# A change to a kernel

A Trainium2 kernel in Tile for eight cores. Each change is traced through the code before it is run; then its result is given, and at the end why.

## The inputs

From the reference program:

~~~python
kernel_name = 'mk_adj_preln_d4_adj_r2_586047'
~~~

The reference program's inputs, by name, type and shape, before any split over the cores:

~~~text
x: bfloat16 [4096, 128]
adj: bfloat16 [4096, 4096]
L0_gnn_weight: bfloat16 [128, 128]
L0_gnn_bias: bfloat16 [128]
L1_gnn_W: bfloat16 [128, 128]
L1_gnn_b: bfloat16 [128]
L2_gnn_W_in: bfloat16 [128, 128]
L2_gnn_W_out: bfloat16 [128, 128]
L3_gnn_W1: bfloat16 [128, 128]
L3_gnn_b1: bfloat16 [128]
L3_gnn_W2: bfloat16 [128, 128]
L3_gnn_b2: bfloat16 [128]
~~~

## The kernel

This version passes the check below. Parts that the changes do not touch are left out, as marked.

~~~python
import math
from contextlib import ExitStack
import numpy as np
import concourse.bass as bass
import concourse.tile as tile
from concourse import mybir
F32 = mybir.dt.float32
BF16 = mybir.dt.bfloat16
U32 = mybir.dt.uint32
ALU = mybir.AluOpType
ACT = mybir.ActivationFunctionType
AX = mybir.AxisListType
N_CORES = 8
N = 4096
F = 128
R = N // N_CORES
H = 2
T = 2
KT = N // 128
HR = R // H
MAXNORM = 1.0 - 0.004
ART_MAX = 0.5 * math.log((1.0 + MAXNORM) / (1.0 - MAXNORM))
ONE_MINUS = float(np.float32(1.0 - 1e-7))
MIN_NORM2 = 1e-30
SMALL = 1e-3
LN_SHIFT = 36
U16 = mybir.dt.uint16
LNEXP = "natural_log_exp_and_others"
def input_shard_spec():
    return {"x": (("core_a", "core_b", "hbm"), None)}
def kernel(tc, ins, outs):
# ... lines 32 to 34 left out
    hd_dram = nc.dram_tensor("hd_table", [N, F], BF16)
    V, S, G, PE = nc.vector, nc.scalar, nc.gpsimd, nc.tensor
    with ExitStack() as st:
        st.enter_context(tc.manual_schedule(engines={mybir.EngineType.PE}))
        const = st.enter_context(tc.tile_pool(name="const", bufs=1))
        big = st.enter_context(tc.tile_pool(name="big", bufs=1))
        gat = st.enter_context(tc.tile_pool(name="gat", bufs=1))
        small = st.enter_context(tc.tile_pool(name="small", bufs=1))
        psum_cm = ExitStack()
        ps = psum_cm.enter_context(tc.tile_pool(name="ps", bufs=1, space=bass.MemoryType.PSUM))
        early = ExitStack()
        work = early.enter_context(tc.tile_pool(name="work", bufs=1))
        gearly = early.enter_context(tc.tile_pool(name="gearly", bufs=1))
        pid = nc.sync.partition_id()
        def acc_tile(cols, name):
            return ps.tile([128, cols], F32, name=name, tag="acc", bufs=3)
        def sm_tile(shape, dt, name):
            return ps.tile(shape, dt, name=name, tag="sm", bufs=3)
        def nosync(later, earlier):
            tc.add_manual_dep(
                later.ins, earlier.ins.name,
                mybir.DependencyInfo(mybir.DependencyClass.NoSync, mybir.DependencyReason.DATA), reason="table order",
            )
        xs = [const.tile([128, T, F], F32, name=f"xs{h}") for h in range(H)]
        x_bf = const.tile([128, H, T, F], BF16, name="x_bf")
# ... lines 60 to 64 left out
        for name in ("L0_gnn_weight", "L1_gnn_W", "L2_gnn_W_in", "L2_gnn_W_out", "L3_gnn_W1", "L3_gnn_W2"):
            w[name] = const.tile([128, F], BF16, name="w_" + name)
        S.dma_start(out=w["L0_gnn_weight"][:], in_=ins["L0_gnn_weight"][:, :])
        bias_b = const.tile([128, F], BF16, name="bias_b")
        S.dma_start(out=bias_b[:], in_=ins["L0_gnn_bias"][:].partition_broadcast(128))
        bias_c = const.tile([128, 1], BF16, name="bias_c")
        S.dma_start(out=bias_c[:], in_=ins["L0_gnn_bias"][:].unsqueeze(1))
        S.preload_act_table_set(LNEXP)
        stage_cm = tc.tile_pool(name="stage", bufs=1)
        stage = stage_cm.__enter__()
        a_nat = [stage.tile([128, H, T, 1024], BF16, name=f"a_nat{c}") for c in range(4)]
# ... lines 76 to 83 left out
        b_l1 = const.tile([1, T, F], BF16, name="b_l1")
        for t in range(T):
            nc.sync.dma_start(out=b_l1[:, t], in_=ins["L1_gnn_b"][:].unsqueeze(0))
        b1c = const.tile([128, 1], BF16, name="b1c")
        nc.sync.dma_start(out=b1c[:], in_=ins["L3_gnn_b1"][:].unsqueeze(1))
        b2_b = const.tile([128, F], BF16, name="b2_b")
        nc.sync.dma_start(out=b2_b[:], in_=ins["L3_gnn_b2"][:].partition_broadcast(128))
        ident = const.tile([128, 128], BF16, name="ident")
        ones_t = const.tile([128, 128], BF16, name="ones_t")
        wide = const.tile([128, 512], BF16, name="wide")
# ... lines 94 to 98 left out
        def column(value, name, parts=128, cols=1):
            c = const.tile([parts, cols], F32, name=name)
            G.memset(c[:], value)
            return c
# ... lines 103 to 105 left out
        mask16 = const.tile([128, 16], BF16, name="mask16")
        HT = H * T
        aT = big.tile([128, N_CORES, H, T, R], BF16, name="aT")
        def pair(pool, shape, dt, name):
            return [pool.tile(shape, dt, name=f"{name}{h}") for h in range(H)]
        GS = [128, N_CORES, T, F]
        g_xt, g_h1 = pair(gearly, GS, BF16, "g_xt"), pair(gearly, GS, BF16, "g_h1")
        g_x1, g_h2 = pair(gearly, GS, BF16, "g_x1"), pair(gearly, GS, BF16, "g_h2")
        g_hd, g_u, g_out = pair(gat, GS, BF16, "g_hd"), pair(gat, GS, BF16, "g_u"), pair(gat, GS, BF16, "g_out")
        g_z = pair(gat, [128, N_CORES, HR], BF16, "g_z")
        g_sq = pair(gat, [128, N_CORES, HR], BF16, "g_sq")
        for h in range(H):
            V.memset(g_sq[h][:], 0.0)
        g_rho = gat.tile([128, N_CORES, H, HR], BF16, name="g_rho")
        MS = [128, T, F]
        m_xt, m_h1, m_x1 = pair(gat, MS, BF16, "m_xt"), pair(gat, MS, BF16, "m_h1"), pair(gat, MS, BF16, "m_x1")
        m_h2, m_hd, m_u = pair(gat, MS, BF16, "m_h2"), pair(gat, MS, BF16, "m_hd"), pair(gat, MS, BF16, "m_u")
        m_out = pair(gat, MS, BF16, "m_out")
        m_z, m_sq = pair(gat, [128, HR], BF16, "m_z"), pair(gat, [3, HR], BF16, "m_sq")
        m_rho = pair(gat, [128, HR], BF16, "m_rho")
        m_cs = gat.tile([128, N_CORES, HT], F32, name="m_cs")
        g_cs = gat.tile([128, N_CORES, HT], F32, name="g_cs")
        hd_view = [hd_dram[:, :].rearrange("(r h p t) f -> h p r t f", r=N_CORES, h=H, t=T)[h] for h in range(H)]
        dests = [b[:] for g in (g_xt, g_h1, g_x1, g_h2, g_hd, g_u, g_out, g_z) for b in g] + hd_view
        dests += [g_rho[:, :, h] for h in range(H)] + [g_sq[h][0:3] for h in range(H)] + [g_cs[:]]
# ... lines 131 to 133 left out
        free_sems = list(cc.sems)
        def gather(dst, src, pattern, how="repeat"):
            s = free_sems.pop(0)
            inc = cc.remote_dma_broadcast_einops(dst, src, remote_sem=s, **{how: pattern})
            cc.wait_inc(s, inc, acquire=[dst])
        PTF = "R p t f -> S p R t f"
        PF = "R p f -> S p R f"
        def sm(name, cols):
            return small.tile([128, cols], F32, name=name)
        def vts(o, i, s1, op0, s2=None, op1=None):
            if op1 is None:
                return V.tensor_scalar(out=o, in0=i, scalar1=s1, scalar2=None, op0=op0)
            return V.tensor_scalar(out=o, in0=i, scalar1=s1, scalar2=s2, op0=op0, op1=op1)
        def power(dst, src, e, bias=0.0):
            first = S.activation(dst, src, ACT.Ln, bias=bias)
            return first, S.activation(dst, dst, ACT.Exp, scale=e)
        def ln_norm2(dst, src):
            return S.activation(dst, src, ACT.Ln, scale=float(2.0**LN_SHIFT))
        def norm_of(dst, lnv):
            return S.activation(dst, lnv, ACT.Exp, scale=0.5, bias=half_dn[:])
        def inv_norm_of(dst, lnv):
            return S.activation(dst, lnv, ACT.Exp, scale=-0.5, bias=half_up[:])
        def layernorm_relu(dst, h, name, rscale=None, src=None):
            src = xs[h][:] if src is None else src
            bn = work.tile([128, T, 6], F32, name="bn" + name)
            mv = work.tile([128, T, 2], F32, name="mv" + name)
            rstd = work.tile([128, T], F32, name="rstd" + name)
            nb = work.tile([128, T], F32, name="nb" + name)
            for t in range(T):
                V.bn_stats(out=bn[:, t], in_=src[:, t])
            for t in range(T):
                V.bn_aggr(out=mv[:, t], in_=bn[:, t])
            ends = power(rstd[:], mv[:, :, 1], -0.5, bias=eps5[:])
            if rscale is not None:
                V.tensor_mul(rstd[:], rstd[:], rscale)
            V.scalar_tensor_tensor(out=nb[:], in0=mv[:, :, 0], scalar=-1.0, in1=rstd[:], op0=ALU.mult, op1=ALU.mult)
            S.activation(dst[:, 0], src[:, 0], ACT.Relu, bias=nb[:, 0:1], scale=rstd[:, 0:1])
            nrm = work.tile([128, F], BF16, name="nrm" + name)
            vts(nrm[:], src[:, 1], rstd[:, 1:2], ALU.mult, nb[:, 1:2], ALU.add)
            vts(dst[:, 1], nrm[:], 0.0, ALU.max)
            return ends
        def row_cols(rh):
            return lambda r, h, t: aT[:, r, h, t, rh * HR : (rh + 1) * HR]
        def half_pass(acc, g, rh, first=False, last=False, lo=0, hi=N_CORES * T):
            gt, h = g
            for i in range(lo, hi):
                r, t = divmod(i, T)
                PE.matmul(
                    acc, lhsT=gt[:, r, t], rhs=row_cols(rh)(r, h, t), start=first and i == 0,
                    stop=last and i == N_CORES * T - 1,
                )
        def both_halves(accs, g, h, first):
            ms = []
            for r in range(N_CORES):
                for t in range(T):
                    for rh in range(H):
                        ms.append(
                            PE.matmul(
                                accs[rh][:], lhsT=g[:, r, t], rhs=row_cols(rh)(r, h, t), start=first and r + t == 0,
                                stop=False,
                            )
                        )
            return ms[0]
        def big_pass(g, name, finish):
            accs = [acc_tile(HR, f"{name}{rh}") for rh in range(H)]
            both_halves(accs, g[0], 0, True)
            half_pass(accs[0][:], (g[1], 1), 0, last=True)
            half_pass(accs[1][:], (g[1], 1), 1, hi=8)
            finish(0, accs[0])
            half_pass(accs[1][:], (g[1], 1), 1, lo=8, last=True)
            finish(1, accs[1])
        def keep_warm(n):
            wt = acc_tile(512, f"warm{len(warmed)}")
            warmed.append(wt)
            for _ in range(n):
                PE.matmul(wt[:], lhsT=ones_t[:], rhs=wide[:], start=True, stop=True)
        warmed = []
# ... lines 211 to 215 left out
        def tanh_over(dst, q, name, cols):
            e, rq = sm("te_" + name, cols), sm("tr_" + name, cols)
            S.activation(e[:], q, ACT.Exp, scale=-2.0)
            V.reciprocal(rq[:], q)
            vts(e[:], e[:], 1.0, ALU.add)
            V.reciprocal(e[:], e[:])
            vts(e[:], e[:], 2.0, ALU.mult, -1.0, ALU.add)
            V.scalar_tensor_tensor(out=dst, in0=e[:], scalar=MAXNORM, in1=rq[:], op0=ALU.min, op1=ALU.mult)
# ... lines 224 to 226 left out
        w0T = const.tile([128, F], BF16, name="w0T")
# ... lines 228 to 230 left out
        hT = work.tile([128, HT, 128], BF16, name="hT")
# ... lines 232 to 239 left out
        bsq = small.tile([128, F], F32, name="bsq")
# ... lines 241 to 246 left out
        hb = const.tile([128, F], F32, name="hb")
        vts(hb[:], bias_b[:], run[:], ALU.mult)
        hbc = const.tile([128, 1], BF16, name="hbc")
# ... lines 250 to 254 left out
        def transpose_rows(r):
            sv = a_nat[r // 2][:, :, :, (r % 2) * R : (r % 2 + 1) * R].rearrange("p i j (h k s) -> p (i j) h k s", h=H, s=T)
            for h in range(H):
                tag, bufs = ("pt", 2) if len(n_pt) % 4 < 2 else ("acc", 3)
                n_pt.append(h)
                pt = ps.tile([128, T, HT, 128], BF16, name="pt", tag=tag, bufs=bufs)
# ... lines 261 to 276 left out
        wb = small.tile([128, 1], BF16, name="wb")
# ... lines 278 to 283 left out
        def two_artanh_over(dst, q, clip, name):
            qq, l1, l2 = sm("qq_" + name, HT), sm("l1_" + name, HT), sm("l2_" + name, HT)
            vts(l2[:], q, SMALL, ALU.max, clip, ALU.min)
            S.activation(l1[:], l2[:], ACT.Ln, bias=1.0, scale=1.0)
            S.activation(l2[:], l2[:], ACT.Ln, bias=1.0, scale=-1.0)
            vts(qq[:], q, SMALL, ALU.max)
            V.reciprocal(qq[:], qq[:])
            V.tensor_sub(l1[:], l1[:], l2[:])
            V.tensor_mul(dst, l1[:], qq[:])
        def norm(dst, n2):
            vts(n2, n2, MIN_NORM2, ALU.max)
            ln_norm2(dst, n2)
            norm_of(dst, dst)
        kap, n2h, nh, n2m, nm = sm("kap", HT), sm("n2h", HT), sm("nh", HT), sm("n2m", HT), sm("nm", HT)
        junk = work.tile([128, F], F32, name="junk")
# ... lines 299 to 318 left out
        V.scalar_tensor_tensor(out=den[:], in0=x2[:], scalar=y2[:], in1=den[:], op0=ALU.mult, op1=ALU.add)
# ... lines 320 to 323 left out
        V.scalar_tensor_tensor(out=q1[:], in0=q2[:], scalar=2.0, in1=q1[:], op0=ALU.mult, op1=ALU.add)
        V.tensor_mul(q1[:], q1[:], ca[:])
        V.scalar_tensor_tensor(out=q1[:], in0=q3[:], scalar=y2[:], in1=q1[:], op0=ALU.mult, op1=ALU.add)
# ... lines 327 to 341 left out
        tmp = work.tile([128, HT, F], F32, name="tmp")
# ... lines 343 to 354 left out
        a_col = early.enter_context(tc.tile_pool(name="acol", bufs=1)).tile(
            [128, N_CORES, H, T, R], BF16, name="a_col"
        )
        def load_cols(rs_, after):
            for r in rs_:
                for h in range(H):
                    lo = r * R + h * HR
                    d = nc.sync.dma_start(
                        out=a_col[:, r, h], in_=adj[lo : lo + HR, bass.ds(pid * R, R)].rearrange("(p t) c -> p t c", t=T)
                    )
                    tc.add_manual_dep(
                        d.ins, after.ins.name,
                        mybir.DependencyInfo(mybir.DependencyClass.Sync, mybir.DependencyReason.DATA),
                        reason="after the gather",
                    )
        sq_rows = const.tile([128, 128], BF16, name="sq_rows")
# ... lines 371 to 374 left out
        eps10 = column(1e-10, "eps10")
        mh_row = column(-0.5, "mh_row", cols=3)
        nsel1, nsel2 = column(-1.0, "nsel1", 3), column(-1.0, "nsel2", 3)
# ... lines 378 to 381 left out
        rsum_ps = ps.tile([128, 512], F32, name="rsum_ps", tag="pt", bufs=2)
        def sums(dst, src, lo, hi):
            for k in range(lo, hi):
                r, h, t = k // 4, (k // 2) % 2, k % 2
                PE.matmul(dst[:], lhsT=ones_t[:], rhs=src[:, r, h, t], start=(k == 0), stop=(k == KT - 1))
        last_lnexp = []
        def finish_l0(h, acc):
            sT = work.tile([128, HR], BF16, name=f"sT{h}")
            S.copy(sT[:], acc[:])
            rT = work.tile([128, HR], BF16, name=f"rT{h}")
            vts(rT[:], sT[:], 0.0, ALU.max)
            s2 = work.tile([128, HR], BF16, name=f"s2{h}")
            V.tensor_tensor(out=s2[:], in0=sT[:], in1=sT[:], op=ALU.mult)
            r2 = work.tile([128, HR], BF16, name=f"r2{h}")
# ... lines 396 to 421 left out
        accs = [acc_tile(HR, f"s_acc{rh}") for rh in range(H)]
# ... lines 423 to 430 left out
        def l1_bias(name):
            zz = [sm_tile([128, T, F], F32, f"zz{name}{h}") for h in range(H)]
            for h in range(H):
                PE.matmul(
                    zz[h][:].rearrange("p t f -> p (t f)"), lhsT=ones_t[0:1, :], rhs=b_l1[:].rearrange("o t f -> o (t f)"),
                    start=True, stop=False,
                )
            return zz
        def l1_half(zz, acc, h, name):
            nT = work.tile([128, HR], BF16, name=f"nT{name}{h}")
            V.tensor_copy(nT[:], acc[:])
            for t in range(T):
                PE.matmul(zz[h][:, t], lhsT=nT[:, t * 128 : (t + 1) * 128], rhs=w["L1_gnn_W"][:], start=False, stop=(t == T - 1))
# ... lines 444 to 448 left out
        def finish_l1a(h, acc):
            l1_half(zza, acc, h, "a")
            silus.append(S.activation(m_x1[h][:], zza[h][:], ACT.Silu))
            gather(g_x1[h][:], m_x1[h][:], PTF)
        big_pass(g_h1, "n_acc", finish_l1a)
        zzb = l1_bias("b")
        sl = pair(work, [128, T, F], F32, "sl")
        def finish_l1b(h, acc):
            l1_half(zzb, acc, h, "b")
            silus.append(S.activation(sl[h][:], zzb[h][:], ACT.Silu))
# ... lines 459 to 469 left out
        rsum_b = const.tile([1, 512], F32, name="rsum_b")
        V.tensor_copy(rsum_b[:], rsum_ps[0:1, :])
        d_b = const.tile([128, 512], F32, name="d_b")
        for i in power(d_b[:], rsum_ps[:], -0.5):
            nosync(i, to_lnexp)
        deg = const.tile([128, 2 * HT], F32, name="deg")
        V.tensor_reduce(out=deg[:, HT:], in_=g_cs[:].rearrange("p r k -> p k r"), op=ALU.add, axis=AX.X)
# ... lines 477 to 492 left out
        d_nat = const.tile([128, HT], F32, name="d_nat")
        for i in power(d_nat[:], deg[:, 0:HT], -0.5):
            nosync(i, to_lnexp)
        rdeg = const.tile([128, 2 * HT], F32, name="rdeg")
# ... lines 497 to 499 left out
        rd_nat = const.tile([128, HT], F32, name="rd_nat")
        V.reciprocal(rd_nat[:], d_nat[:])
        oT = work.tile([128, 512], BF16, name="oT")
# ... lines 503 to 506 left out
        def l2_add(h, src, i0):
            for t in range(T):
                i = i0 + h * T + t
                last = V.scalar_tensor_tensor(
                    out=xs[h][:, t], in0=src[:, t], scalar=rdeg[:, i : i + 1], in1=xs[h][:, t], op0=ALU.mult, op1=ALU.add
                )
            return last
# ... lines 514 to 522 left out
        for h in range(H):
# ... lines 524 to 531 left out
            gather(g_hd[h][:], m_hd[h][:], PTF)
# ... lines 533 to 536 left out
        work = st.enter_context(tc.tile_pool(name="work2", bufs=1))
        vpool = st.enter_context(tc.tile_pool(name="vpool", bufs=1))
        NCH, NBUF = 4, 3
        pk = [[vpool.tile([128, 4, HR], U32, name=f"pk{b}_{c}") for c in range(NCH)] for b in range(NBUF)]
# ... lines 541 to 544 left out
        xb = [work.tile([128, T, F], F32, name=f"xb{h}") for h in range(H)]
        for h in range(H):
            G.tensor_tensor(out=xb[h][:], in0=xs[h][:], in1=b2_b[:].unsqueeze(1).to_broadcast([128, T, F]), op=ALU.add)
        idx16 = [const.tile([128, 4 * T + 1], U16, name=f"idx16_{h}") for h in range(H)]
        for h in range(H):
            G.memset(idx16[h][:, 4 * T :], 0)
# ... lines 551 to 553 left out
        b1f = const.tile([128, 1], F32, name="b1f")
        G.tensor_copy(b1f[:], b1c[:])
        own_sq = [const.tile([128, T], F32, name=f"own_sq{h}") for h in range(H)]
        def finish_l3(h, acc):
            yT = work.tile([128, HR], BF16, name=f"yT{h}")
            V.tensor_tensor(out=yT[:], in0=acc[:], in1=d_b[:, h * HR : (h + 1) * HR], op=ALU.mult)
            zT_ps = sm_tile([128, HR], F32, f"zT_ps{h}")
            PE.matmul(zT_ps[:], lhsT=w["L3_gnn_W1"][:], rhs=yT[:], start=True, stop=True)
            z1 = work.tile([128, HR], F32, name=f"z1{h}")
            S.activation(z1[:], zT_ps[:], ACT.Identity, bias=b1f[:])
            z1v = z1[:].rearrange("f (t p) -> f t p", t=T)
            V.scalar_tensor_tensor(
                out=m_z[h][:].rearrange("f (p t) -> f t p", t=T), in0=z1v, scalar=0.1, in1=z1v, op0=ALU.mult, op1=ALU.max
            )
            gather(g_z[h][:], m_z[h][:], PF)
        sq_ps = [None] * H
        def square_rows(h):
            zsq = work.tile([128, HR], F32, name=f"zsq{h}")
            S.activation(zsq[:], m_z[h][:], ACT.Square)
            sq_ps[h] = sm_tile([3, HR], F32, f"sq_ps{h}")
            PE.matmul(sq_ps[h][:], lhsT=mh_row[:], rhs=zsq[:], start=True, stop=True)
        accs = [acc_tile(HR, f"y_acc{rh}") for rh in range(H)]
        both_halves(accs, g_hd[0], 0, True)
        half_pass(accs[0][:], (g_hd[1], 1), 0, last=True)
        half_pass(accs[1][:], (g_hd[1], 1), 1, hi=5)
        finish_l3(0, accs[0])
        half_pass(accs[1][:], (g_hd[1], 1), 1, lo=5, last=True)
        keep_warm(1)
        square_rows(0)
        finish_l3(1, accs[1])
        keep_warm(3)
        square_rows(1)
        keep_warm(4)
        def near(e, o, i):
            return S.copy(o, i) if e else V.tensor_copy(o, i)
        for h in range(H):
            hi = work.tile([3, HR], BF16, name=f"hi{h}")
            left = work.tile([3, HR], F32, name=f"left{h}")
            near(h, hi[:], sq_ps[h][:])
            V.scalar_tensor_tensor(out=left[:], in0=hi[:], scalar=nsel1[:], in1=sq_ps[h][:], op0=ALU.mult, op1=ALU.add)
            near(h, hi[:], left[:])
            V.scalar_tensor_tensor(out=m_sq[h][:], in0=hi[:], scalar=nsel2[:], in1=left[:], op0=ALU.mult, op1=ALU.add)
            gather(g_sq[h][0:3], m_sq[h][:], PF)
        psum_cm.close()
        ps2 = st.enter_context(tc.tile_pool(name="ps2", bufs=1, space=bass.MemoryType.PSUM))
        def own_squares(h):
            own_ps = ps2.tile([128, T], F32, name=f"own_ps{h}", tag="x", bufs=2)
            for t in range(T):
                PE.matmul(
                    own_ps[:, t : t + 1], lhsT=m_sq[h][:].rearrange("o (p t) -> o t p", t=T)[:, t], rhs=ones_t[0:3, 0:1],
                    start=True, stop=True,
                )
            vts(own_sq[h][:], own_ps[:], 1.0 + 2.0**-21, ALU.mult)
        def keep_warm2(n):
            wt = ps2.tile([128, 512], F32, name=f"warm2_{len(warmed)}", tag="x", bufs=2)
            warmed.append(wt)
            for _ in range(n):
                PE.matmul(wt[:], lhsT=ones_t[:], rhs=wide[:], start=True, stop=True)
        mx8 = [const.tile([128, 8], F32, name=f"mx8_{i}") for i in range(HT)]
        idx = [const.tile([128, 4], U32, name=f"idx{i}") for i in range(HT)]
        s4 = [const.tile([128, T, 4], F32, name=f"s4_{h}") for h in range(H)]
        d2n = [const.tile([128, T], F32, name=f"d2n{h}") for h in range(H)]
        gr = [[vpool.tile([128, F], BF16, name=f"gr{i}_{j}") for j in range(4)] for i in range(HT)]
        def nearest(h):
            sv = s4[h]
            for t in range(T):
                words = mx8[h * T + t][:].bitcast(BF16)
                vts(sv[:, t], words[:, 1:8:2], -2.0, ALU.mult, 0.0, ALU.max)
            S.activation(sv[:], sv[:], ACT.Ln, bias=eps10[:])
            S.activation(sv[:], sv[:], ACT.Exp, scale=0.5)
            S.activation(sv[:], sv[:], ACT.Exp, scale=-0.5)
            deg2 = sm(f"deg2{h}", T)
            V.tensor_reduce(out=deg2[:], in_=sv[:], op=ALU.add, axis=AX.X)
            V.tensor_add(deg2[:], deg2[:], deg[:, h * T : (h + 1) * T])
            power(d2n[h][:], deg2[:], -0.5)
            ra = sm(f"ra{h}", T)
            V.tensor_mul(ra[:], d2n[h][:], rd_nat[:, h * T : (h + 1) * T])
            rdg = work.tile([128, T, 128], BF16, name=f"rdg{h}")
            S.mul(rdg[:, 0], ident[:], ra[:, 0:1])
            vts(rdg[:, 1], ident[:], ra[:, 1:2], ALU.mult)
            for t in range(T):
                vts(m_u[h][:, t], m_hd[h][:, t], ra[:, t : t + 1], ALU.mult)
            return rdg
        def send_scaled(h, rdg):
            rho_ps = ps2.tile([128, T, 128], F32, name="rho_ps", tag="x", bufs=2)
            PE.matmul(rho_ps[:].rearrange("p t q -> p (t q)"), lhsT=ones_t[:], rhs=rdg[:].rearrange("p t q -> p (t q)"), start=True, stop=True)
            S.copy(m_rho[h][:].rearrange("m (p t) -> m t p", t=T), rho_ps[:])
            gather(g_rho[:, :, h], m_rho[h][:], PF)
            gather(g_u[h][:], m_u[h][:], PTF)
        o_ps = [ps2.tile([128, HR], F32, name=f"o_ps{h}", tag="o", bufs=2) for h in range(H)]
        for i in range(HT):
            if i % T == 0:
                own_squares(i // T)
            lh = m_z[i // T][:].rearrange("f (p t) -> f t p", t=T)[:, i % T]
            cand = work.tile([128, NCH, 8], F32, name=f"cand{i}")
            for c in range(NCH):
                ch, q = divmod(c, 2)
                vps = ps2.tile([128, 4, HR], F32, name="vps", tag="vps", bufs=2)
                halves = [(vps[:, 2 * k : 2 * k + 2], slice(q * 4 + 2 * k, q * 4 + 2 * k + 2)) for k in range(2)]
                for o_, sl_ in halves:
                    PE.matmul(o_, lhsT=lh, rhs=g_z[ch][:, sl_], start=True, stop=False)
                for o_, sl_ in halves:
                    PE.matmul(o_, lhsT=sq_rows[:], rhs=g_sq[ch][:, sl_], start=False, stop=True)
                words = pk[i % NBUF][c]
                S.activation(
                    words[:].bitcast(BF16).rearrange("p c (n w) -> p c n w", w=2)[:, :, :, 1], vps[:], ACT.Identity,
                    bias=own_sq[i // T][:, i % T : i % T + 1],
                )
                V.max(out=cand[:, c], in_=words[:].bitcast(F32).rearrange("p c n -> p (c n)"))
            V.max(out=mx8[i][:], in_=cand[:].rearrange("p a e -> p (a e)"))
            low = mx8[i][:].bitcast(U16)[:, 0:8:2]
            V.tensor_copy(idx[i][:], low)
            V.tensor_copy(idx16[i // T][:, 4 * (i % T) : 4 * (i % T) + 4], low)
            for j in range(4):
# ... lines 668 to 671 left out
            if i == T - 1:
                rdg0 = nearest(0)
            elif i == T:
                send_scaled(0, rdg0)
            elif i == HT - 1:
                both_halves(o_ps, g_u[0], 0, True)
                keep_warm2(8)
                send_scaled(1, nearest(1))
                keep_warm2(6)
                both_halves(o_ps, g_u[1], 1, False)
        NI = 4 * T * 16
        rho4 = []
        for h in range(H):
            rg = work.tile([128, NI + 4], BF16, name=f"rg{h}")
            G.indirect_copy(rg[:], g_rho[:].rearrange("p r h n -> p (r h n)"), idx16[h][:], i_know_this_is_slow=True)
            rm = work.tile([128, 4 * T, 16], BF16, name=f"rm{h}")
            V.tensor_tensor(
                out=rm[:], in0=rg[:, 0:NI].rearrange("p (s q) -> p s q", q=16),
                in1=mask16[:].unsqueeze(1).to_broadcast([128, 4 * T, 16]), op=ALU.mult,
            )
            rho4.append(work.tile([128, T, 4], F32, name=f"rho4_{h}"))
            V.tensor_reduce(out=rho4[h][:].rearrange("p t j -> p (t j)"), in_=rm[:], op=ALU.add, axis=AX.X)
        dg = [vpool.tile([128, 4, 128], BF16, name=f"dg{i}") for i in range(HT)]
        for h in range(H):
            cw = work.tile([128, T, 4], F32, name=f"cw{h}")
            V.tensor_tensor(
                out=cw[:], in0=s4[h][:], in1=rho4[h][:], op=ALU.mult
            )
            for t in range(T):
                i = h * T + t
                for j in range(4):
                    if j % 2:
                        S.mul(dg[i][:, j], ident[:], cw[:, t, j : j + 1])
                    else:
                        vts(dg[i][:, j], ident[:], cw[:, t, j : j + 1], ALU.mult)
                for j in range(4):
                    PE.matmul(
                        o_ps[h][:, t * 128 : (t + 1) * 128], lhsT=gr[i][j][:], rhs=dg[i][:, j], start=False,
                        stop=(t == T - 1 and j == 3),
                    )
            oo = work.tile([128, HR], BF16, name=f"oo{h}")
            S.copy(oo[:], o_ps[h][:])
            f_ps = ps2.tile([128, T, F], F32, name="f_ps", tag="x", bufs=2)
            for t in range(T):
                PE.matmul(f_ps[:, t], lhsT=oo[:, t * 128 : (t + 1) * 128], rhs=w["L3_gnn_W2"][:], start=True, stop=True)
# ... lines 717 to 726 left out
~~~

## The check

Each version is built for the chip and then run in the instruction-level simulator with its race detector on. The run must end, and the outputs must be finite and agree with the reference within bounds. A version can fail by a data race, a semaphore race, a deadlock, NaN or inf, wrong values, a read of memory that it has not written, or a refusal by the build. The simulator fills memory that was never written with NaN and refuses most reads of bytes that still belong to an earlier tile. Tile gives a tile its slot at its first write; tiles of one tag take their slots in the order in which the code first writes them, while other ready work may be reordered; a deadlock over slots is found when the kernel is built. The race detector takes semaphore waits and drains, with what follows from them, as order. Queue order serves between TensorE's matmuls and transposes, except in the row-tile case below; on another engine it does not order a compute instruction's write after an earlier compute instruction's read, whatever the distance. It also counts as data races, when nothing orders them, two engines on one PSUM bank and 32-partition quadrant, reads included; two matmuls from different row tiles of one tiling mode into one bank and quadrant; and two Pool instructions in which different Q7 cores both read or both write the same 16 partitions, the cores being counted from each operand's start partition. A wait on an engine's compute instruction covers its earlier compute instructions. Most reads of SBUF or PSUM bytes last written under another tensor's name are refused, padding included.

## Change 1, to the kernel above

~~~diff
--- before.py
+++ after.py
@@ -103,6 +103,8 @@
         eps5 = column(1e-5, "eps5")
         half_up = column(0.5 * LN_SHIFT * math.log(2.0), "half_up")
         half_dn = column(-0.5 * LN_SHIFT * math.log(2.0), "half_dn")
+        word_of = const.tile([128, 4 * H * T + 1], U16, name="word_of")
+        G.memset(word_of[:], 0)
         mask16 = const.tile([128, 16], BF16, name="mask16")
         HT = H * T
         aT = big.tile([128, N_CORES, H, T, R], BF16, name="aT")
@@ -116,7 +118,7 @@
         g_sq = pair(gat, [128, N_CORES, HR], BF16, "g_sq")
         for h in range(H):
             V.memset(g_sq[h][:], 0.0)
-        g_rho = gat.tile([128, N_CORES, H, HR], BF16, name="g_rho")
+        g_rho = pair(gat, [128, N_CORES, HR], BF16, "g_rho")
         MS = [128, T, F]
         m_xt, m_h1, m_x1 = pair(gat, MS, BF16, "m_xt"), pair(gat, MS, BF16, "m_h1"), pair(gat, MS, BF16, "m_x1")
         m_h2, m_hd, m_u = pair(gat, MS, BF16, "m_h2"), pair(gat, MS, BF16, "m_hd"), pair(gat, MS, BF16, "m_u")
@@ -127,7 +129,7 @@
         g_cs = gat.tile([128, N_CORES, HT], F32, name="g_cs")
         hd_view = [hd_dram[:, :].rearrange("(r h p t) f -> h p r t f", r=N_CORES, h=H, t=T)[h] for h in range(H)]
         dests = [b[:] for g in (g_xt, g_h1, g_x1, g_h2, g_hd, g_u, g_out, g_z) for b in g] + hd_view
-        dests += [g_rho[:, :, h] for h in range(H)] + [g_sq[h][0:3] for h in range(H)] + [g_cs[:]]
+        dests += [b[:] for b in g_rho] + [g_sq[h][0:3] for h in range(H)] + [g_cs[:]]
         cc = st.enter_context(
             tc.collective(replica_groups=[list(range(N_CORES))], shared_outs=dests, sems=len(dests))
         )
@@ -529,6 +531,8 @@
                 S.copy(iT[1][:], i_acc[1][:])
             last_add = l2_add(h, pin[h], 0)
             layernorm_relu(m_hd[h], h, f"c{h}", rscale=d_nat[:, h * T : (h + 1) * T])
+        st.enter_context(tc.manual_schedule(engines={mybir.EngineType.Pool}))
+        for h in range(H):
             gather(g_hd[h][:], m_hd[h][:], PTF)
         keep_warm(12)
         for h in range(H):
@@ -536,68 +540,68 @@
         early.close()
         work = st.enter_context(tc.tile_pool(name="work2", bufs=1))
         vpool = st.enter_context(tc.tile_pool(name="vpool", bufs=1))
-        NCH, NBUF = 4, 3
+        NCH, NBUF = 4, 2
         pk = [[vpool.tile([128, 4, HR], U32, name=f"pk{b}_{c}") for c in range(NCH)] for b in range(NBUF)]
         for b in range(NBUF):
             for c in range(NCH):
                 ch, q = divmod(c, 2)
                 G.iota(pk[b][c][:], pattern=[[R, 4], [1, HR]], base=q * 4 * R + ch * HR, channel_multiplier=0)
+        b1f = const.tile([128, 1], F32, name="b1f")
+        G.tensor_copy(b1f[:], b1c[:])
         xb = [work.tile([128, T, F], F32, name=f"xb{h}") for h in range(H)]
-        for h in range(H):
-            G.tensor_tensor(out=xb[h][:], in0=xs[h][:], in1=b2_b[:].unsqueeze(1).to_broadcast([128, T, F]), op=ALU.add)
-        idx16 = [const.tile([128, 4 * T + 1], U16, name=f"idx16_{h}") for h in range(H)]
-        for h in range(H):
-            G.memset(idx16[h][:, 4 * T :], 0)
         with nc.allow_low_precision("a column of the identity's blocks holds a single one"):
             mk = V.tensor_reduce(out=mask16[:], in_=ident[:].rearrange("p (g q) -> p q g", q=16), op=ALU.add, axis=AX.X)
         nosync(mk, last_add)
-        b1f = const.tile([128, 1], F32, name="b1f")
-        G.tensor_copy(b1f[:], b1c[:])
         own_sq = [const.tile([128, T], F32, name=f"own_sq{h}") for h in range(H)]
-        def finish_l3(h, acc):
-            yT = work.tile([128, HR], BF16, name=f"yT{h}")
-            V.tensor_tensor(out=yT[:], in0=acc[:], in1=d_b[:, h * HR : (h + 1) * HR], op=ALU.mult)
-            zT_ps = sm_tile([128, HR], F32, f"zT_ps{h}")
-            PE.matmul(zT_ps[:], lhsT=w["L3_gnn_W1"][:], rhs=yT[:], start=True, stop=True)
-            z1 = work.tile([128, HR], F32, name=f"z1{h}")
-            S.activation(z1[:], zT_ps[:], ACT.Identity, bias=b1f[:])
-            z1v = z1[:].rearrange("f (t p) -> f t p", t=T)
-            V.scalar_tensor_tensor(
-                out=m_z[h][:].rearrange("f (p t) -> f t p", t=T), in0=z1v, scalar=0.1, in1=z1v, op0=ALU.mult, op1=ALU.max
-            )
-            gather(g_z[h][:], m_z[h][:], PF)
         sq_ps = [None] * H
         def square_rows(h):
             zsq = work.tile([128, HR], F32, name=f"zsq{h}")
             S.activation(zsq[:], m_z[h][:], ACT.Square)
             sq_ps[h] = sm_tile([3, HR], F32, f"sq_ps{h}")
             PE.matmul(sq_ps[h][:], lhsT=mh_row[:], rhs=zsq[:], start=True, stop=True)
+        def split_squares(h):
+            hi = work.tile([3, HR], BF16, name=f"hi{h}")
+            left = work.tile([3, HR], F32, name=f"left{h}")
+            V.tensor_copy(hi[:], sq_ps[h][:])
+            V.scalar_tensor_tensor(out=left[:], in0=hi[:], scalar=nsel1[:], in1=sq_ps[h][:], op0=ALU.mult, op1=ALU.add)
+            V.tensor_copy(hi[:], left[:])
+            V.scalar_tensor_tensor(out=m_sq[h][:], in0=hi[:], scalar=nsel2[:], in1=left[:], op0=ALU.mult, op1=ALU.add)
+            gather(g_sq[h][0:3], m_sq[h][:], PF)
         accs = [acc_tile(HR, f"y_acc{rh}") for rh in range(H)]
         both_halves(accs, g_hd[0], 0, True)
         half_pass(accs[0][:], (g_hd[1], 1), 0, last=True)
         half_pass(accs[1][:], (g_hd[1], 1), 1, hi=5)
-        finish_l3(0, accs[0])
+        st.enter_context(tc.manual_schedule(engines={mybir.EngineType.DVE, mybir.EngineType.Activation}))
+        z1 = pair(work, [128, HR], F32, "z1")
+        zT_ps = [None] * H
+        def scaled_z(h):
+            yT = work.tile([128, HR], BF16, name=f"yT{h}")
+            V.tensor_tensor(out=yT[:], in0=accs[h][:], in1=d_b[:, h * HR : (h + 1) * HR], op=ALU.mult)
+            zT_ps[h] = sm_tile([128, HR], F32, f"zT_ps{h}")
+            PE.matmul(zT_ps[h][:], lhsT=w["L3_gnn_W1"][:], rhs=yT[:], start=True, stop=True)
+            S.activation(z1[h][:], zT_ps[h][:], ACT.Identity, bias=b1f[:])
+        def leaky(h):
+            z1v = z1[h][:].rearrange("f (t p) -> f t p", t=T)
+            V.scalar_tensor_tensor(
+                out=m_z[h][:].rearrange("f (p t) -> f t p", t=T), in0=z1v, scalar=0.1, in1=z1v, op0=ALU.mult, op1=ALU.max
+            )
+        scaled_z(0)
+        leaky(0)
+        gather(g_z[0][:], m_z[0][:], PF)
         half_pass(accs[1][:], (g_hd[1], 1), 1, lo=5, last=True)
-        keep_warm(1)
         square_rows(0)
-        finish_l3(1, accs[1])
+        scaled_z(1)
+        split_squares(0)
+        leaky(1)
+        gather(g_z[1][:], m_z[1][:], PF)
         keep_warm(3)
         square_rows(1)
-        keep_warm(4)
-        def near(e, o, i):
-            return S.copy(o, i) if e else V.tensor_copy(o, i)
-        for h in range(H):
-            hi = work.tile([3, HR], BF16, name=f"hi{h}")
-            left = work.tile([3, HR], F32, name=f"left{h}")
-            near(h, hi[:], sq_ps[h][:])
-            V.scalar_tensor_tensor(out=left[:], in0=hi[:], scalar=nsel1[:], in1=sq_ps[h][:], op0=ALU.mult, op1=ALU.add)
-            near(h, hi[:], left[:])
-            V.scalar_tensor_tensor(out=m_sq[h][:], in0=hi[:], scalar=nsel2[:], in1=left[:], op0=ALU.mult, op1=ALU.add)
-            gather(g_sq[h][0:3], m_sq[h][:], PF)
         psum_cm.close()
         ps2 = st.enter_context(tc.tile_pool(name="ps2", bufs=1, space=bass.MemoryType.PSUM))
+        def x_tile(shape, name):
+            return ps2.tile(shape, F32, name=name, tag="x", bufs=1)
         def own_squares(h):
-            own_ps = ps2.tile([128, T], F32, name=f"own_ps{h}", tag="x", bufs=2)
+            own_ps = x_tile([128, T], f"own_ps{h}")
             for t in range(T):
                 PE.matmul(
                     own_ps[:, t : t + 1], lhsT=m_sq[h][:].rearrange("o (p t) -> o t p", t=T)[:, t], rhs=ones_t[0:3, 0:1],
@@ -605,115 +609,193 @@
                 )
             vts(own_sq[h][:], own_ps[:], 1.0 + 2.0**-21, ALU.mult)
         def keep_warm2(n):
-            wt = ps2.tile([128, 512], F32, name=f"warm2_{len(warmed)}", tag="x", bufs=2)
+            wt = ps2.tile([128, 4, HR], F32, name="warm2", tag="vps", bufs=3)
             warmed.append(wt)
             for _ in range(n):
-                PE.matmul(wt[:], lhsT=ones_t[:], rhs=wide[:], start=True, stop=True)
+                PE.matmul(wt[:, 0:2], lhsT=ones_t[:], rhs=wide[:], start=True, stop=True)
         mx8 = [const.tile([128, 8], F32, name=f"mx8_{i}") for i in range(HT)]
         idx = [const.tile([128, 4], U32, name=f"idx{i}") for i in range(HT)]
-        s4 = [const.tile([128, T, 4], F32, name=f"s4_{h}") for h in range(H)]
+        nbr = const.tile([128, HT, 4], U16, name="nbr")
+        s4 = const.tile([128, HT, 4], F32, name="s4")
         d2n = [const.tile([128, T], F32, name=f"d2n{h}") for h in range(H)]
         gr = [[vpool.tile([128, F], BF16, name=f"gr{i}_{j}") for j in range(4)] for i in range(HT)]
-        def nearest(h):
-            sv = s4[h]
-            for t in range(T):
-                words = mx8[h * T + t][:].bitcast(BF16)
-                vts(sv[:, t], words[:, 1:8:2], -2.0, ALU.mult, 0.0, ALU.max)
-            S.activation(sv[:], sv[:], ACT.Ln, bias=eps10[:])
-            S.activation(sv[:], sv[:], ACT.Exp, scale=0.5)
-            S.activation(sv[:], sv[:], ACT.Exp, scale=-0.5)
-            deg2 = sm(f"deg2{h}", T)
-            V.tensor_reduce(out=deg2[:], in_=sv[:], op=ALU.add, axis=AX.X)
-            V.tensor_add(deg2[:], deg2[:], deg[:, h * T : (h + 1) * T])
-            power(d2n[h][:], deg2[:], -0.5)
-            ra = sm(f"ra{h}", T)
-            V.tensor_mul(ra[:], d2n[h][:], rd_nat[:, h * T : (h + 1) * T])
-            rdg = work.tile([128, T, 128], BF16, name=f"rdg{h}")
-            S.mul(rdg[:, 0], ident[:], ra[:, 0:1])
-            vts(rdg[:, 1], ident[:], ra[:, 1:2], ALU.mult)
-            for t in range(T):
-                vts(m_u[h][:, t], m_hd[h][:, t], ra[:, t : t + 1], ALU.mult)
-            return rdg
-        def send_scaled(h, rdg):
-            rho_ps = ps2.tile([128, T, 128], F32, name="rho_ps", tag="x", bufs=2)
-            PE.matmul(rho_ps[:].rearrange("p t q -> p (t q)"), lhsT=ones_t[:], rhs=rdg[:].rearrange("p t q -> p (t q)"), start=True, stop=True)
-            S.copy(m_rho[h][:].rearrange("m (p t) -> m t p", t=T), rho_ps[:])
-            gather(g_rho[:, :, h], m_rho[h][:], PF)
-            gather(g_u[h][:], m_u[h][:], PTF)
-        o_ps = [ps2.tile([128, HR], F32, name=f"o_ps{h}", tag="o", bufs=2) for h in range(H)]
-        for i in range(HT):
-            if i % T == 0:
-                own_squares(i // T)
+        deg2 = [sm(f"deg2{h}", T) for h in range(H)]
+        ra = [sm(f"ra{h}", T) for h in range(H)]
+        rdg = pair(work, [128, T, 128], BF16, "rdg")
+        cand = [work.tile([128, NCH, 8], F32, name=f"cand{i}") for i in range(HT)]
+        o_ps = ps2.tile([128, H, HR], F32, name="o_ps", tag="o", bufs=1)
+        vps = {}
+        def products(i, c):
+            ch, q = divmod(c, 2)
+            vps[i, c] = ps2.tile([128, 4, HR], F32, name="vps", tag="vps", bufs=3)
             lh = m_z[i // T][:].rearrange("f (p t) -> f t p", t=T)[:, i % T]
-            cand = work.tile([128, NCH, 8], F32, name=f"cand{i}")
-            for c in range(NCH):
-                ch, q = divmod(c, 2)
-                vps = ps2.tile([128, 4, HR], F32, name="vps", tag="vps", bufs=2)
-                halves = [(vps[:, 2 * k : 2 * k + 2], slice(q * 4 + 2 * k, q * 4 + 2 * k + 2)) for k in range(2)]
-                for o_, sl_ in halves:
-                    PE.matmul(o_, lhsT=lh, rhs=g_z[ch][:, sl_], start=True, stop=False)
-                for o_, sl_ in halves:
-                    PE.matmul(o_, lhsT=sq_rows[:], rhs=g_sq[ch][:, sl_], start=False, stop=True)
-                words = pk[i % NBUF][c]
-                S.activation(
-                    words[:].bitcast(BF16).rearrange("p c (n w) -> p c n w", w=2)[:, :, :, 1], vps[:], ACT.Identity,
-                    bias=own_sq[i // T][:, i % T : i % T + 1],
-                )
-                V.max(out=cand[:, c], in_=words[:].bitcast(F32).rearrange("p c n -> p (c n)"))
-            V.max(out=mx8[i][:], in_=cand[:].rearrange("p a e -> p (a e)"))
+            for k in range(0, 4, 2):
+                PE.matmul(
+                    vps[i, c][:, k : k + 2], lhsT=lh, rhs=g_z[ch][:, q * 4 + k : q * 4 + k + 2], start=True, stop=False
+                )
+        def squares(i, c):
+            ch, q = divmod(c, 2)
+            for k in range(0, 4, 2):
+                PE.matmul(
+                    vps[i, c][:, k : k + 2], lhsT=sq_rows[:], rhs=g_sq[ch][:, q * 4 + k : q * 4 + k + 2], start=False, stop=True
+                )
+        def pack(i, c):
+            S.activation(
+                pk[i % NBUF][c][:].bitcast(BF16).rearrange("p c (n w) -> p c n w", w=2)[:, :, :, 1], vps[i, c][:],
+                ACT.Identity, bias=own_sq[i // T][:, i % T : i % T + 1],
+            )
+        def best(i, c):
+            V.max(out=cand[i][:, c], in_=pk[i % NBUF][c][:].bitcast(F32).rearrange("p c n -> p (c n)"))
+        def best_of_tile(i):
+            V.max(out=mx8[i][:], in_=cand[i][:].rearrange("p a e -> p (a e)"))
             low = mx8[i][:].bitcast(U16)[:, 0:8:2]
             V.tensor_copy(idx[i][:], low)
-            V.tensor_copy(idx16[i // T][:, 4 * (i % T) : 4 * (i % T) + 4], low)
-            for j in range(4):
+            V.tensor_copy(nbr[:, i], low)
+            vts(s4[:, i], mx8[i][:].bitcast(BF16)[:, 1:8:2], -2.0, ALU.mult, 0.0, ALU.max)
+        def rows_of(i, js):
+            for j in js:
                 G.indirect_dma_start(
                     out=gr[i][j][:], out_offset=None, in_=hd_dram[:, :],
                     in_offset=bass.IndirectOffsetOnAxis(ap=idx[i][:, j : j + 1], axis=0),
                 )
-            if i == T - 1:
-                rdg0 = nearest(0)
-            elif i == T:
-                send_scaled(0, rdg0)
-            elif i == HT - 1:
-                both_halves(o_ps, g_u[0], 0, True)
-                keep_warm2(8)
-                send_scaled(1, nearest(1))
-                keep_warm2(6)
-                both_halves(o_ps, g_u[1], 1, False)
-        NI = 4 * T * 16
-        rho4 = []
-        for h in range(H):
-            rg = work.tile([128, NI + 4], BF16, name=f"rg{h}")
-            G.indirect_copy(rg[:], g_rho[:].rearrange("p r h n -> p (r h n)"), idx16[h][:], i_know_this_is_slow=True)
-            rm = work.tile([128, 4 * T, 16], BF16, name=f"rm{h}")
+        def similarity(h):
+            sv = s4[:, h * T : (h + 1) * T]
+            S.activation(sv, sv, ACT.Ln, bias=eps10[:])
+            S.activation(sv, sv, ACT.Exp, scale=0.5)
+            S.activation(sv, sv, ACT.Exp, scale=-0.5)
+        def degrees(h):
+            V.tensor_reduce(out=deg2[h][:], in_=s4[:, h * T : (h + 1) * T], op=ALU.add, axis=AX.X)
+            V.tensor_add(deg2[h][:], deg2[h][:], deg[:, h * T : (h + 1) * T])
+        def ratios(h):
+            V.tensor_mul(ra[h][:], d2n[h][:], rd_nat[:, h * T : (h + 1) * T])
+        def scaled_rows(h):
+            for t in range(T):
+                vts(m_u[h][:, t], m_hd[h][:, t], ra[h][:, t : t + 1], ALU.mult)
+        def ratio_diag(h):
+            for t in range(T):
+                S.mul(rdg[h][:, t], ident[:], ra[h][:, t : t + 1])
+        def ratio_rows(h):
+            rho_ps = x_tile([128, T, 128], f"rho_ps{h}")
+            PE.matmul(
+                rho_ps[:].rearrange("p t q -> p (t q)"), lhsT=ones_t[:], rhs=rdg[h][:].rearrange("p t q -> p (t q)"),
+                start=True, stop=True,
+            )
+            return rho_ps
+        def ratio_copy(h, rho_ps):
+            S.copy(m_rho[h][:].rearrange("m (p t) -> m t p", t=T), rho_ps[:])
+        steps = [(0, 0), (0, 1), (1, 0), (0, 2), (0, 3), (1, 1), (1, 2), (1, 3)]
+        steps += [(i, c) for i in range(2, HT) for c in range(NCH)]
+        for i, c in steps:
+            if (i, c) == (0, 1):
+                split_squares(1)
+                for h in range(H):
+                    G.tensor_tensor(
+                        out=xb[h][:], in0=xs[h][:], in1=b2_b[:].unsqueeze(1).to_broadcast([128, T, F]), op=ALU.add
+                    )
+            products(i, c)
+            if (i, c) == (0, 0):
+                own_squares(0)
+            squares(i, c)
+            if (i, c) == (3, 2):
+                rho0 = ratio_rows(0)
+            pack(i, c)
+            best(i, c)
+            if (i, c) == (0, 2):
+                own_squares(1)
+            if (i, c) == (2, 1):
+                similarity(0)
+                degrees(0)
+            if (i, c) == (2, 3):
+                power(d2n[0][:], deg2[0][:], -0.5)
+            if c == NCH - 1:
+                best_of_tile(i)
+                if i < 2:
+                    rows_of(i, range(4))
+            if (i, c) == (2, 3):
+                ratios(0)
+                scaled_rows(0)
+                rows_of(2, (0,))
+                gather(g_u[0][:], m_u[0][:], PTF)
+                rows_of(2, (1, 2))
+            if (i, c) == (3, 1):
+                ratio_diag(0)
+            if (i, c) == (3, 2):
+                ratio_copy(0, rho0)
+                gather(g_rho[0][:], m_rho[0][:], PF)
+                rows_of(2, (3,))
+        for r in range(N_CORES):
+            for t in range(T):
+                PE.matmul(
+                    o_ps[:].rearrange("p h n -> p (h n)"), lhsT=g_u[0][:, r, t], rhs=aT[:, r, 0, t], start=(r + t == 0), stop=False
+                )
+        similarity(1)
+        degrees(1)
+        power(d2n[1][:], deg2[1][:], -0.5)
+        rows_of(3, (0, 1))
+        ratios(1)
+        scaled_rows(1)
+        gather(g_u[1][:], m_u[1][:], PTF)
+        ratio_diag(1)
+        ratio_copy(1, ratio_rows(1))
+        gather(g_rho[1][:], m_rho[1][:], PF)
+        keep_warm2(10)
+        NS = HT * 4
+        flat = nbr[:].rearrange("p i j -> p (i j)")
+        code = work.tile([128, NS], U16, name="code")
+        vts(word_of[:, 0:NS], flat, 9, ALU.logical_shift_right, 7, ALU.logical_shift_left)
+        vts(code[:], flat, 1, ALU.logical_shift_right, 127, ALU.bitwise_and)
+        V.tensor_tensor(out=word_of[:, 0:NS], in0=word_of[:, 0:NS], in1=code[:], op=ALU.bitwise_or)
+        vts(code[:], flat, HR + 1, ALU.bitwise_and)
+        own = pair(work, [128, NS, 16, 2], BF16, "own")
+        sel = pair(work, [128, NS, 2], BF16, "sel")
+        for h in range(H):
+            for k in range(2):
+                vts(sel[h][:, :, k], code[:], float(h * HR + k), ALU.is_equal)
             V.tensor_tensor(
-                out=rm[:], in0=rg[:, 0:NI].rearrange("p (s q) -> p s q", q=16),
-                in1=mask16[:].unsqueeze(1).to_broadcast([128, 4 * T, 16]), op=ALU.mult,
+                out=own[h][:], in0=mask16[:].unsqueeze(1).unsqueeze(3).to_broadcast([128, NS, 16, 2]),
+                in1=sel[h][:].unsqueeze(2).to_broadcast([128, NS, 16, 2]), op=ALU.mult,
             )
-            rho4.append(work.tile([128, T, 4], F32, name=f"rho4_{h}"))
-            V.tensor_reduce(out=rho4[h][:].rearrange("p t j -> p (t j)"), in_=rm[:], op=ALU.add, axis=AX.X)
+        rg = pair(work, [128, NS * 16 + 2], U32, "rg")
+        rho4 = pair(work, [128, NS], F32, "rho4")
+        def look_up(h):
+            G.indirect_copy(
+                rg[h][:], g_rho[h][:].rearrange("p r n -> p (r n)").bitcast(U32), word_of[:], i_know_this_is_slow=True
+            )
+            v = rg[h][:, 0 : NS * 16].bitcast(BF16).rearrange("p (s q) -> p s q", q=32)
+            V.tensor_tensor(out=own[h][:].rearrange("p s q k -> p s (q k)"), in0=v, in1=own[h][:].rearrange("p s q k -> p s (q k)"), op=ALU.mult)
+            V.tensor_reduce(out=rho4[h][:], in_=own[h][:].rearrange("p s q k -> p s (q k)"), op=ALU.add, axis=AX.X)
+        look_up(0)
+        rows_of(3, (2, 3))
+        look_up(1)
+        cw = work.tile([128, HT, 4], F32, name="cw")
+        V.tensor_add(rho4[1][:], rho4[1][:], rho4[0][:])
+        V.tensor_mul(cw[:].rearrange("p i j -> p (i j)"), rho4[1][:], s4[:].rearrange("p i j -> p (i j)"))
+        for h in range(H):
+            half_pass(o_ps[:, h], (g_u[1], 1), h)
         dg = [vpool.tile([128, 4, 128], BF16, name=f"dg{i}") for i in range(HT)]
-        for h in range(H):
-            cw = work.tile([128, T, 4], F32, name=f"cw{h}")
-            V.tensor_tensor(
-                out=cw[:], in0=s4[h][:], in1=rho4[h][:], op=ALU.mult
-            )
-            for t in range(T):
-                i = h * T + t
+        for i in range(HT):
+            for j in range(4):
+                wt = cw[:, i, j : j + 1]
+                if j == 3:
+                    S.mul(dg[i][:, j], ident[:], wt)
+                elif j == 2:
+                    G.tensor_scalar(out=dg[i][:, j], in0=ident[:], scalar1=wt, scalar2=None, op0=ALU.mult)
+                else:
+                    vts(dg[i][:, j], ident[:], wt, ALU.mult)
+        oo = pair(work, [128, HR], BF16, "oo")
+        for h in range(H):
+            for t in range(T):
                 for j in range(4):
-                    if j % 2:
-                        S.mul(dg[i][:, j], ident[:], cw[:, t, j : j + 1])
-                    else:
-                        vts(dg[i][:, j], ident[:], cw[:, t, j : j + 1], ALU.mult)
-                for j in range(4):
+                    i = h * T + t
                     PE.matmul(
-                        o_ps[h][:, t * 128 : (t + 1) * 128], lhsT=gr[i][j][:], rhs=dg[i][:, j], start=False,
-                        stop=(t == T - 1 and j == 3),
+                        o_ps[:, h, t * 128 : (t + 1) * 128], lhsT=gr[i][j][:], rhs=dg[i][:, j], start=False,
+                        stop=(i == HT - 1 and j == 3),
                     )
-            oo = work.tile([128, HR], BF16, name=f"oo{h}")
-            S.copy(oo[:], o_ps[h][:])
-            f_ps = ps2.tile([128, T, F], F32, name="f_ps", tag="x", bufs=2)
-            for t in range(T):
-                PE.matmul(f_ps[:, t], lhsT=oo[:, t * 128 : (t + 1) * 128], rhs=w["L3_gnn_W2"][:], start=True, stop=True)
+        for h in range(H):
+            S.copy(oo[h][:], o_ps[:, h])
+            f_ps = ps2.tile([128, 4, HR], F32, name=f"f_ps{h}", tag="vps", bufs=3)[:, 0].rearrange("p (t f) -> p t f", t=T)
+            for t in range(T):
+                PE.matmul(f_ps[:, t], lhsT=oo[h][:, t * 128 : (t + 1) * 128], rhs=w["L3_gnn_W2"][:], start=True, stop=True)
             for t in range(T):
                 V.scalar_tensor_tensor(
                     out=m_out[h][:, t], in0=f_ps[:, t], scalar=d2n[h][:, t : t + 1], in1=xb[h][:, t], op0=ALU.mult, op1=ALU.add
~~~

### Trace

1. The diff, hunk by hunk.
- `word_of` [128, 17] U16 in `const`, zeroed by Pool.
- `g_rho` becomes two [128, 8, 256] BF16 tiles, and `dests` follows, with the same count.
- Pool goes under manual order before the `g_hd` gathers.
- `NBUF` goes from 3 to 2. `b1f` moves up, `xb` moves into the later loop, and `idx16` goes.
- `finish_l3` is split into `scaled_z` and `leaky`; the split of the squares becomes `split_squares`; DVE and Activation go under manual order. `split_squares(1)` moves into the step loop.
- PSUM `ps2`: `x` has 1 buffer, `vps` has 3, `o_ps` is one tile, and warm-up and `f_ps` share `vps`.
- The search is reordered by `steps`. The lookup uses U32 words, and the last products go tile by tile.

2. PSUM space. `x` is [128, 2, 128] F32, 1024 B, so one bank. `vps` is [128, 4, 256] F32, 4096 B, two banks times 3, so 6. `o_ps` is 2 x 256 x 4 = 2048 B, one bank. The sum is 8 banks of 8. It fits, but it also means `ps2` covers every bank that `ps` (acc 3, sm 3, pt 2) held.

3. Accumulation in the single `o_ps` bank. The first product has `start=(r + t == 0)` over all 512 columns; the Trainium skill's PSUM page says that this clears the bank's bits once and later matmuls without it add. `half_pass(o_ps[:, h], ...)` has `first=False`, and the `dg` products have `start=False`. Both `S.copy(oo[h][:], o_ps[:, h])` follow all PE writes, so no engine pair shares the bank unordered.

4. `vps` tiles. `products` writes [128, 2, 256], 512 fp32, one bank, with `start=True`; `squares` adds with `start=False`. The bank holds nothing else in between: `own_squares(0)` goes to `x`. Warm-up writes `wt[:, 0:2]` from `wide[:]` of 512 columns; counts match, though the shapes are [2, 256] against [512]. Whether the builder asks for equal shapes is not printed; a small refusal risk stays open.

5. Slots of `sm` (3). First writes: `zT_ps0`, `sq_ps0`, `zT_ps1`, `sq_ps1`. The fourth reuses the slot of `zT_ps0`, read by `S.activation(z1[h][:], zT_ps[h][:]...)` in `scaled_z(0)`, earlier in program order. `x`, one slot: `own_ps0` is read by the `vts` before `own_ps1` at (0, 2); `rho_ps0` at (3, 2) is copied by `ratio_copy(0, rho0)` before `rho_ps1`. These queues do not cross.

6. Life of `sq_ps[1]`. `square_rows(1)` writes it as an `sm` tile of pool `ps`. The next line is `psum_cm.close()`, and `ps2` is opened over the same memory. The removed lines read `sq_ps[h]` for both h before the close. Now `split_squares(1)` runs at `if (i, c) == (0, 1)`: its `V.tensor_copy(hi[:], sq_ps[h][:])` and `in1=sq_ps[h][:]` come after the close. Is anything of `ps2` needed before it?

7. First trip by hand. (0, 0): `products(0, 0)` first writes a `vps` tile, two banks; `own_squares(0)` writes `x`; `squares`; `pack` on Activation; `best(0, 0)` on DVE. Then (0, 1): `split_squares(1)` on DVE. DVE is now in program order, so its first read of `sq_ps1` stands behind the `own_sq` `vts` and `best(0, 0)`. `best(0, 0)` needs `pack(0, 0)`, which needs `products(0, 0)`, which needs a `ps2` slot.

8. What the slot waits for. A tile's release depends on all of its accessors, and `sq_ps1`'s last accessors are the DVE instructions of `split_squares(1)`. If `ps2` waits for the release of `ps`, or if the banks of the first `vps` tile or of `x` are the bank of `sq_ps1`, the cycle closes: PE waits for DVE's read, DVE waits for `best(0, 0)`, and that waits for PE. The manual order on DVE prevents the read from being pulled forward. Only if release is per range and the three banks touched at (0, 0) miss the `sq_ps1` bank is there a way through. The tag layout of `ps` depends on left-out lines.

9. Other outcome of the same access: were the tile dead at the close, the read would hit bytes of another tile or be refused. Either way the read after the close is the weak point.

10. Tile reuse of `pk`. Tile 2 packs into `pk[0][c]` after `best(0, c)`, which precedes it in `steps`; only the high halves are rewritten, and the low halves keep the iota. (1, 0) runs third and writes `pk[1][0]`, which tile 0 never uses. Closed by `pk[i % NBUF][c]`.

11. Lookup arithmetic. An id is r*512 + h*256 + n. A word of `g_rho[h]` is r*128 + n//2: `(flat >> 9) << 7` or `(flat >> 1) & 127` gives it. `code = flat & 257` keeps bit 8 and bit 0; `sel[h][:, :, k]` compares with h*256 + k. For id 769: r=1, h=1, n=1, word 128, code 257, so h=1 k=1. Right. Output counts: 16*16+2 = 258, which takes 17 index columns; `word_of` has 17, the last zero from the memset. Only 0:256 is read.

12. Operands. `own` is built from `mask16` with steps 0, 1, 0 and `sel` with steps 2, 0, 1: three free dims, within a 4-D layout with partitions. The product is in place on equal patterns. The reduce writes F32. `G.tensor_scalar` touches SBUF only, so Pool stays off PSUM.

13. Moved reads. `degrees(0)` follows `similarity(0)` at (2, 1), after tiles 0 and 1 wrote `s4[:, 0:2]` (tile 1's (1, 3) is step 8). `ratios(0)` follows `power(d2n[0])`. `rows_of` follows `best_of_tile`. `m_sq[1]` is written at (0, 1), before `own_squares(1)` at (0, 2), and `g_sq[1]` is gathered before `squares(0, 2)`. SBUF shrinks by 16 KiB from `pk` against a few KiB of growth.

14. Weighing. Arithmetic, accumulation and slots inside `ps2` close. The fault standing is `sq_ps[1]` read after `psum_cm.close()` behind work that already needs the memory of the closed pool, under fixed DVE and PE order. The forecast is a slot deadlock found at build, with a pass possible if bank ranges are released one at a time and do not meet.

Verdict before the run: it deadlocks (chance of passing: 36 in 100).

### Result

The version deadlocked.

~~~text
concourse.bass_interp.DeadlockException: Deadlock detected!
Core 0, ins I-1523, BassTilePoolBoundary (release boundary of pool ps) from kernel.py::599 deadlocked waiting for instruction I-1579, InstTensorCopy from kernel.py::565 to complete in instruction I-1523
Core 0, ins I-1523, BassTilePoolBoundary (release boundary of pool ps) from kernel.py::599 deadlocked waiting for instruction I-1580, InstTensorScalarPtr from kernel.py::566 to complete in instruction I-1523
Core 0, ins I-1524, BassTilePoolBoundary (alloc boundary of pool ps2) from kernel.py::600 deadlocked waiting for instruction I-1523, BassTilePoolBoundary (release boundary of pool ps) from kernel.py::599 to complete in instruction I-1524
Core 0, ins I-1567, InstMatmult from kernel.py::633 deadlocked waiting for instruction I-1524, BassTilePoolBoundary (alloc boundary of pool ps2) from kernel.py::600 to complete in instruction I-1567
Core 0, ins I-1568, InstMatmult from kernel.py::633 deadlocked waiting for instruction I-1524, BassTilePoolBoundary (alloc boundary of pool ps2) from kernel.py::600 to complete in instruction I-1568
Core 0, ins I-1568, InstMatmult from kernel.py::633 deadlocked waiting for instruction I-1567, InstMatmult from kernel.py::633 to start in instruction I-1568
Core 0, ins I-1570, InstMatmult from kernel.py::606 deadlocked waiting for instruction I-1524, BassTilePoolBoundary (alloc boundary of pool ps2) from kernel.py::600 to complete in instruction I-1570
Core 0, ins I-1570, InstMatmult from kernel.py::606 deadlocked waiting for instruction I-1568, InstMatmult from kernel.py::633 to start in instruction I-1570
Core 0, ins I-1571, InstMatmult from kernel.py::606 deadlocked waiting for instruction I
~~~

## Trying a fix

Steps 6 to 8 found it. I-1523 (line 599) releases `ps` and waits for I-1579 and I-1580 (lines 565, 566), `split_squares(1)`; I-1567 (633) and I-1570 (606) wait for `ps2`'s I-1524. The message is cut. Both reads must precede the close.

~~~diff
--- before.py
+++ after.py
@@ -597,4 +597,5 @@
         keep_warm(3)
         square_rows(1)
+        split_squares(1)
         psum_cm.close()
         ps2 = st.enter_context(tc.tile_pool(name="ps2", bufs=1, space=bass.MemoryType.PSUM))
@@ -688,5 +689,4 @@
         for i, c in steps:
             if (i, c) == (0, 1):
-                split_squares(1)
                 for h in range(H):
                     G.tensor_tensor(
~~~

Ahead of the close, `split_squares(1)` needs only `sq_ps[1]`, which `square_rows(1)` has just fed, so DVE reaches it without any `ps2` product. The count of gathers stays the same, and `m_sq[1]` and `g_sq[1]` are still produced before `own_squares(1)` and `squares(0, 2)`. Slots and PSUM totals do not change. The remaining risk is a fault hidden behind the deadlock, such as in the `U32` lookup or a left-out line; a pass is likely. Chance of passing: 85 in 100.

The patched version passed the check.

The pass confirms that no second fault hid behind the deadlock in the simulator; the patched version was not run on a chip. It cures the fault. Given up is the split's place after the first step, an overlap the pool boundary never allowed. "Both reads must precede the close" is too strong: standing before `own_squares(0)`'s `vts` in DVE's order would do. "needs only `sq_ps[1]`" omits `nsel1` and `nsel2`.

## Why change 1 failed

The deciding rule is in the message: by default, a new pool's allocation over the same memory waits for the old pool's release as a whole, and that release waits for every user of its tiles, those written after the close included. The message is cut before DVE's own link, which the code gives: in DVE's manual order `own_squares(0)`'s `vts` stands ahead of `split_squares(1)`, and it reads a `ps2` tile. Before the change the loop over both halves read `sq_ps[h]` ahead of `psum_cm.close()`, and DVE was not under `manual_schedule`, so no `ps2` work stood before those reads.

On a chip. The build stops while the instructions are being ordered, so no program exists and nothing reaches a chip.

The trace in hindsight. The forecast was right, and steps 6 to 8 decided it.

Step 8's way out, "Only if release is per range", is settled by the message: one boundary stands for the whole pool, so which banks meet does not matter, nor does the tag layout attributed to left-out lines. Step 9's alternative of a dead tile does not occur: the boundary waits for the readers.

Step 4's doubt about `wt[:, 0:2]` against `wide[:]` is settled by the patched version, which keeps that line and passed. So are the other closed steps' lines, as far as the check reaches: the patched version keeps them too.

To carry over. When a change leaves a use of a pool's tile past that pool's close, on an engine whose order is fixed, check whether anything earlier on that engine needs, directly or through another engine, a tile of the pool opened over the same memory.
